# Context fed transposed from the host and split straight from SBUF, with the vector engine's drain order rearranged

A Trainium2 kernel in raw Bass, reviewed for correctness before it was run.

## The reference

~~~python
import numpy as np
import jax
import jax.numpy as jnp
def _softmax(x, axis=-1):
    return jax.nn.softmax(x, axis=axis)
def _gelu(x):
    return jax.nn.gelu(x, approximate=True)
def _silu(x):
    return jax.nn.silu(x)
def _sigmoid(x):
    return jax.nn.sigmoid(x)
def _layernorm(x, axis=-1, eps=1e-05):
    m = jnp.mean(x, axis=axis, keepdims=True)
    v = jnp.var(x, axis=axis, keepdims=True)
    return (x - m) / jnp.sqrt(v + eps)
def _scatter_add(tgt, idx, src, axis=0):
    return tgt.at[idx].add(src)
def _segment_sum(src, seg, n):
    return jax.ops.segment_sum(src, seg, n)
kernel_name = 'mk_xattn_ffn_d1_seqx_r4_0defcc'
def setup_inputs(seed: int=0):
    np.random.seed(seed)
    _w = jnp.asarray
    def _rec_inputs():
        import jax
        import jax.numpy as jnp
        _rk = jax.random.key(seed)
        x = 7.22e-05 + 1 * jax.random.normal(jax.random.fold_in(_rk, 1), (64, 128, 256), jnp.float32)
        _lenS = 128 - jax.random.randint(jax.random.fold_in(_rk, 7), (64,), 0, max(1, 128 // 4) + 1, jnp.int32)
        _lenS2 = 128 - jax.random.randint(jax.random.fold_in(_rk, 8), (64,), 0, max(1, 128 // 4) + 1, jnp.int32)
        _ctx_768P = jax.random.normal(jax.random.fold_in(_rk, 11), (64, 16, 192), jnp.float32)
        _ctx_768c = jax.random.dirichlet(jax.random.fold_in(_rk, 511), 0.3 * jnp.ones((16,), jnp.float32), (64, 128))
        _ctx_768t = jnp.einsum('bsk,bkd->bsd', _ctx_768c, _ctx_768P)
        _ctx_768t = _ctx_768t * jax.lax.rsqrt(jnp.mean(jnp.square(_ctx_768t)) + 1e-12) * 0.953939
        ctx_768 = -0.000191848 + 0.999787 * (_ctx_768t + 0.3 * jax.random.normal(jax.random.fold_in(_rk, 611), (64, 128, 192), jnp.float32))
        return (x, ctx_768)
    x, ctx_768 = _rec_inputs()
    def _L0_xattn_setup():
        import jax, jax.numpy as jnp
        import numpy as np
        HEADS = 16
        DIM_HEAD = 64
        QUERY_DIM = 256
        CONTEXT_DIM = 192
        INNER = HEADS * DIM_HEAD
        SCALE = DIM_HEAD ** (-0.5)
        key = jax.random.key(seed)
        ks = jax.random.split(key, 7)
        B, Sq, Skv = (4, 512, 512)
        x = jax.random.normal(ks[0], (B, Sq, QUERY_DIM), dtype=jnp.float32)
        context = jax.random.normal(ks[1], (B, Skv, CONTEXT_DIM), dtype=jnp.float32)
        w_q = jax.random.normal(ks[2], (QUERY_DIM, INNER), dtype=jnp.float32) / np.sqrt(QUERY_DIM)
        w_k = jax.random.normal(ks[3], (CONTEXT_DIM, INNER), dtype=jnp.float32) / np.sqrt(CONTEXT_DIM)
        w_v = jax.random.normal(ks[4], (CONTEXT_DIM, INNER), dtype=jnp.float32) / np.sqrt(CONTEXT_DIM)
        w_o = jax.random.normal(ks[5], (INNER, QUERY_DIM), dtype=jnp.float32) / np.sqrt(INNER)
        b_o = jax.random.normal(ks[6], (QUERY_DIM,), dtype=jnp.float32) * 0.02
        return {'x': x, 'context': context, 'w_q': w_q, 'w_k': w_k, 'w_v': w_v, 'w_o': w_o, 'b_o': b_o}
    _L0_xattn_all = _L0_xattn_setup()
    _L0_xattn_in = {k: v for k, v in _L0_xattn_all.items() if k in ('w_q', 'w_k', 'w_v', 'w_o', 'b_o')}
    del _L0_xattn_all
    def _L0_ffn_setup():
        import jax, jax.numpy as jnp
        import numpy as np
        B, T, D, H, E = (4, 512, 256, 512, 8)
        TOP_K = int(E * 0.25)
        key = jax.random.key(seed)
        ks = jax.random.split(key, 6)
        x = jax.random.normal(ks[0], (B, T, D), dtype=jnp.float32)
        gate = jax.random.normal(ks[1], (D, E), dtype=jnp.float32)
        W1 = jax.random.normal(ks[2], (E, D, H), dtype=jnp.float32) * D ** (-0.5)
        b1 = jnp.zeros((E, H), dtype=jnp.float32)
        W2 = jax.random.normal(ks[3], (E, H, D), dtype=jnp.float32) * H ** (-0.5)
        b2 = jnp.zeros((E, D), dtype=jnp.float32)
        return {'x': x, 'gate': gate, 'W1': W1, 'b1': b1, 'W2': W2, 'b2': b2}
    _L0_ffn_all = _L0_ffn_setup()
    _L0_ffn_in = {k: v for k, v in _L0_ffn_all.items() if k in ('gate', 'W1', 'b1', 'W2', 'b2')}
    del _L0_ffn_all
    return {'x': x, 'ctx_768': ctx_768, 'L0_xattn_w_q': _L0_xattn_in['w_q'], 'L0_xattn_w_k': _L0_xattn_in['w_k'], 'L0_xattn_w_v': _L0_xattn_in['w_v'], 'L0_xattn_w_o': _L0_xattn_in['w_o'], 'L0_xattn_b_o': _L0_xattn_in['b_o'], 'L0_ffn_gate': _L0_ffn_in['gate'], 'L0_ffn_W1': _L0_ffn_in['W1'], 'L0_ffn_b1': _L0_ffn_in['b1'], 'L0_ffn_W2': _L0_ffn_in['W2'], 'L0_ffn_b2': _L0_ffn_in['b2']}
def reference(x, ctx_768, L0_xattn_w_q, L0_xattn_w_k, L0_xattn_w_v, L0_xattn_w_o, L0_xattn_b_o, L0_ffn_gate, L0_ffn_W1, L0_ffn_b1, L0_ffn_W2, L0_ffn_b2):
    import jax
    import jax.numpy as jnp
    def _L0_xattn_ref(x, context, w_q, w_k, w_v, w_o, b_o):
        import jax, jax.numpy as jnp
        import numpy as np
        HEADS = 16
        DIM_HEAD = 64
        QUERY_DIM = 256
        CONTEXT_DIM = 192
        INNER = HEADS * DIM_HEAD
        SCALE = DIM_HEAD ** (-0.5)
        B, Sq, _ = x.shape
        Skv = context.shape[1]
        q = (x @ w_q).reshape(B, Sq, HEADS, DIM_HEAD).transpose(0, 2, 1, 3)
        k = (context @ w_k).reshape(B, Skv, HEADS, DIM_HEAD).transpose(0, 2, 1, 3)
        v = (context @ w_v).reshape(B, Skv, HEADS, DIM_HEAD).transpose(0, 2, 1, 3)
        sim = jnp.einsum('bhid,bhjd->bhij', q, k) * SCALE
        attn = jax.nn.softmax(sim, axis=-1)
        out = jnp.einsum('bhij,bhjd->bhid', attn, v)
        out = out.transpose(0, 2, 1, 3).reshape(B, Sq, INNER)
        return out @ w_o + b_o
    def _L0_ffn_ref(x, gate, W1, b1, W2, b2):
        import jax, jax.numpy as jnp
        import numpy as np
        B, T, D, H, E = (4, 512, 256, 512, 8)
        TOP_K = int(E * 0.25)
        raw_gate = jax.nn.softmax(jnp.einsum('btd,de->bte', x, gate), axis=-1)
        topk_scores, topk_idx = jax.lax.top_k(raw_gate, TOP_K)
        mask = jax.nn.one_hot(topk_idx, E, dtype=raw_gate.dtype).sum(axis=-2)
        gate_topk = mask * raw_gate
        gate_topk = gate_topk / jnp.maximum(gate_topk.sum(axis=-1, keepdims=True), 1e-12)
        h = jax.nn.relu(jnp.einsum('btd,edh->beth', x, W1) + b1[None, :, None, :])
        expert_out = jnp.einsum('beth,ehd->betd', h, W2) + b2[None, :, None, :]
        out = jnp.einsum('bte,betd->btd', gate_topk, expert_out)
        return out
    x = x + _L0_xattn_ref(_layernorm(x, axis=-1), ctx_768, L0_xattn_w_q, L0_xattn_w_k, L0_xattn_w_v, L0_xattn_w_o, L0_xattn_b_o)
    x = x + _L0_ffn_ref(_layernorm(x, axis=-1), L0_ffn_gate, L0_ffn_W1, L0_ffn_b1, L0_ffn_W2, L0_ffn_b2)
    return x
_drawn_inputs = setup_inputs
def setup_inputs(seed=0):
    import zlib
    import numpy as np
    out = dict(_drawn_inputs(seed))
    spreads = {'L0_ffn_b1': (0.0, 0.1), 'L0_ffn_b2': (0.0, 0.1)}
    factors = {}
    for name, (base, spread) in spreads.items():
        noise = np.random.default_rng([zlib.crc32(name.encode()), seed]).standard_normal(out[name].shape)
        drawn = base * np.exp(spread * noise) if base else spread * noise
        out[name] = jnp.asarray(drawn.astype(out[name].dtype))
    for name, factor in factors.items():
        out[name] = (out[name] * factor).astype(out[name].dtype)
    return out
~~~

## The kernel before

This version passed the check below.

Parts that the change does not touch are left out, as marked.

~~~python
from contextlib import ExitStack
import numpy as np
import concourse.bass as bass
from concourse import mybir
F32, F32R, I32, BF16 = mybir.dt.float32, mybir.dt.float32r, mybir.dt.int32, mybir.dt.bfloat16
ALU = mybir.AluOpType
ACT = mybir.ActivationFunctionType
AX = mybir.AxisListType
P = 128
HEAD = 64
EPS_LN = 1e-5
GUARD = 1e-12
TOP = 2
BIG = float(1 << 17)
EARLIER, PREV, CUR, NEXT = "earlier", "prev", "cur", "next"
class Signal:
    def __init__(self, sem, events, pairs):
        self.sem, self.events, self.pairs = sem, events, pairs
    def present(self, it):
        last = {EARLIER: self.pairs + 1, PREV: self.pairs, CUR: self.pairs - 1, NEXT: self.pairs - 2}
        first = {EARLIER: 2, PREV: 1, CUR: 0, NEXT: -1}
        return [name for name, of in self.events if first[of] <= it <= last[of]]
    def before(self, it):
        return sum(len(self.present(j)) for j in range(-1, it))
    def at(self, it, name):
# ... lines 26 to 29 left out
        return it * len(names) + (self.before(2) - 2 * len(names) + names.index(name) + 1)
def wait(engine, signal, it, name, back=0):
    value = signal.at(it, name)
    if isinstance(value, int):
        value -= back
        if value > 0:
            engine.wait_ge(signal.sem, value)
    else:
        engine.wait_ge(signal.sem, value - back)
def program(nc, x, ctx, w_q, w_k, w_v, w_o, b_o, gate, W1, b1, W2, b2, out):
    tokens, D = x.shape
    C = ctx.shape[1]
    INNER = w_q.shape[1]
    HEADS = INNER // HEAD
    E, _, H = W1.shape
    PAIRS = tokens // (2 * P)
    HALF = HEADS // 2
    CHUNKS = INNER // P
    SCALE = HEAD ** -0.5
    DC = D // P
    HC = H // P
    TILE = 2 * P
    REGION = tokens + TILE
    TILES = (TOP * tokens + E * (TILE - 1)) // TILE
    ROW = D + 1 + E
    assert C == P + HEAD and D == 2 * P and HEADS == 16 and PAIRS >= 4
    lists = nc.dram_tensor("lists", ((E + 1) * REGION, ROW), F32, kind="Internal").ap()
    A_SLOTS = [
        [("q10", CUR), ("k10", CUR), ("l0", EARLIER)],
        [("o0", PREV)],
        [("k11", CUR), ("q11", CUR)],
        [("f0", EARLIER), ("o1", PREV)],
        [("v10", CUR), ("v11", CUR), ("t0", NEXT), ("t1", NEXT)],
        [("q00", NEXT), ("k00", NEXT)],
        [("q01", NEXT), ("v00", NEXT)],
        [("y0", PREV), ("y1", PREV), ("k01", NEXT), ("v01", NEXT)],
    ]
    OUT_SLOTS = [
        [("k01", NEXT), ("v01", NEXT)],
        [("q10", CUR), ("k10", CUR), ("l0", EARLIER)],
        [("o0", PREV)],
        [("k11", CUR), ("q11", CUR), ("f0", EARLIER), ("o1", PREV)],
        [("v10", CUR), ("v11", CUR), ("t0", NEXT), ("t1", NEXT)],
        [],
        [("q00", NEXT), ("k00", NEXT), ("q01", NEXT), ("v00", NEXT)],
        [("y0", PREV), ("y1", PREV)],
    ]
    A_EVENTS = [e for slot in A_SLOTS for e in slot]
    A_BANKS = 4
    assert len(A_EVENTS) % A_BANKS == 0
    HI_EVENTS = [e for e in A_EVENTS if e[0][0] in "tqk"]
    UNITS = [(f"u{n}", CUR) for n in range(8)]
    LATE = [("u6", PREV), ("u7", PREV)] + [(f"u{n}", CUR) for n in range(6)]
    NEAR = [("u7", PREV)] + [(f"u{n}", CUR) for n in range(7)]
    VALUES = {1: ("w3", PREV), 3: ("w0", CUR), 5: ("w1", CUR), 7: ("w2", CUR)}
    LAST = {0: ("w2", PREV), 2: ("w3", PREV), 4: ("w0", CUR), 6: ("w1", CUR)}
    ex = ExitStack()
    with ex:
        def sem(name):
            return ex.enter_context(nc.semaphore(name))
        def signal(name, events):
            return Signal(sem(name), events, PAIRS)
        psum = [ex.enter_context(nc.psum_tensor(f"bank_{n}", [P, 512], F32))
                for n in ("a0", "a1", "a2", "a3", "s0", "s1", "t", "v")]
        bank_a, bank_s, bank_t, bank_v = psum[0:4], psum[4:6], psum[6], psum[7]
        def sb_in(stack):
            return lambda name, shape, dt=F32: stack.enter_context(nc.sbuf_tensor(name, shape, dt))
        keep = sb_in(ex)
        ident = keep("ident", [P, P])
        before = keep("before", [P, E, E])
        run = keep("run", [P, E])
        region0 = keep("region0", [P, E])
        RAWS = 5
        UNIT = 1024
        STEPS = 4
        SPARE = STEPS * 2 * ROW - 2 * UNIT
        stage = keep("stage", [P, RAWS * UNIT + SPARE])
        pad = keep("pad", [P, 2, ROW])
        STAGED = []
# ... lines 109 to 116 left out
        with ExitStack() as a:
# ... lines 118 to 162 left out
            slot = sb("slot", [P, 2, 2], I32)
            def wide(t, n):
                return t.rearrange("p (m o) -> p m o", o=1).to_broadcast([P, t.shape[1], n])
            w_hi, w_lo = sem("w_hi"), sem("w_lo")
            zeroed = sem("zeroed")
            x_in, c_in, r_in, x1_out = sem("x_in"), sem("c_in"), sem("r_in"), sem("x1_out")
            sent = sem("sent")
            a_full, a_done = signal("a_full", A_EVENTS), signal("a_done", A_EVENTS)
            a_hi = signal("a_hi", HI_EVENTS)
            s_full, s_low, s_exp = signal("s_full", UNITS), signal("s_low", UNITS), signal("s_exp", UNITS)
            s_inv, s_norm = signal("s_inv", NEAR), signal("s_norm", UNITS)
            t_full, t_copy = signal("t_full", LATE), signal("t_copy", LATE)
            v_full, v_hi = (signal(name, list(VALUES.values())) for name in ("v_full", "v_hi"))
            v_lo = signal("v_lo", list(LAST.values()))
            dve_step = signal("dve_step", [("g_neg", EARLIER)] + [(s, PREV) for s in ("bn2_0", "bn2_1", "agg2", "ln2")])
            route_step = signal("route_step", [(s, EARLIER) for s in (
                "g_best", "g_sum", "g_where", "g_inv", "g_one", "g_mask", "g_sel", "g_w", "p_pos", "p_one", "p_slot", "slot")])
            ln1_step = signal("ln1_step", [("bn1_0", NEXT), ("bn1_1", NEXT), ("agg1", NEXT), ("ln1", NEXT)])
            pool_step = signal("pool_step", [
                ("shift1", NEXT), ("rstd1", NEXT), ("ids", EARLIER), ("shift2", PREV), ("rstd2", PREV), ("xres", CUR)])
            copied = signal("copied", [("copied", EARLIER)])
            routed = signal("routed", [("routed", EARLIER)])
            g_exps = signal("g_exps", [("g_exp", EARLIER)])
            WEIGHTS = [([w_q[c * P:(c + 1) * P, :]], wq[0][:, c, :], wq[1][:, c, :]) for c in range(DC)]
            for w, d, d2 in ((w_k, wk, wk2), (w_v, wv, wv2)):
# ... lines 188 to 192 left out
            NW = len(WEIGHTS)
            Q_READY, K_READY, V_READY = DC, DC + 2, DC + 4
            WHEN = {(-1, 4): (0, Q_READY), (-1, 5): (Q_READY, K_READY), (-1, 6): (K_READY, V_READY),
# ... lines 196 to 199 left out
            def raw_of(n, like=None):
                raw = stage[:, n * UNIT:(n + 1) * UNIT] if n < RAWS else stage_more[:, n - RAWS, :]
                return raw.rearrange("p (c d) -> p c d", c=4) if like is not None and len(like.shape) == 3 else raw
            def iterations(engine, body):
                body(-1)
# ... lines 205 to 210 left out
                body(PAIRS + 1)
            def has(it, of):
                first, last = {EARLIER: (2, PAIRS + 1), PREV: (1, PAIRS), CUR: (0, PAIRS - 1), NEXT: (-1, PAIRS - 2)}[of]
                return not isinstance(it, int) or first <= it <= last
            def a_bank(it, name):
                here = a_full.present(it) if isinstance(it, int) else [n for n, _ in A_EVENTS]
                return bank_a[(a_full.before(it if isinstance(it, int) else 2) + here.index(name)) % A_BANKS]
            block = a.enter_context(nc.Block())
            @block.sync
            def _(sp):
                def load_x(it):
                    row = (it + 1) * (2 * P)
                    src = x[bass.ds(row, 2 * P), :].rearrange("(b p) d -> p b d", p=P)
                    sp.dma_start(xin[:, :, :], src).then_inc(x_in, 16)
                    cs = ctx[bass.ds(row, 2 * P), :].rearrange("(b p) d -> p b d", p=P)
                    sp.dma_start(cin[:, :, 0:C], cs).then_inc(c_in, 16)
                    sp.dma_start(cin[:, :, C:2 * P], cs[:, :, P:C]).then_inc(c_in, 16)
                load_x(-1)
                for n, (sources, hi, _) in enumerate(WEIGHTS):
                    rows_each = P // len(sources)
                    for k, src in enumerate(sources):
                        sp.dma_start(raw_of(n, hi)[k * rows_each:(k + 1) * rows_each], src).then_inc(w_raw[n], 16)
                sp.dma_start(bo[:, :], b_o.rearrange("(o d) -> o d", o=1).to_broadcast([P, D])).then_inc(const, 16)
                sp.dma_start(gate_sb[:, :, :], gate.rearrange("(c p) e -> p c e", p=P)).then_inc(const, 16)
                sp.wait_ge(made, 18)
                sp.dma_start(out[tokens:tokens + TILE, :].rearrange("(b p) d -> p b d", p=P),
                             pad[:, :, 0:D]).then_inc(x1_out, 16)
                def body(it):
                    if has(it, NEXT) and not (isinstance(it, int) and it < 0):
                        wait(sp, ln1_step, it - 1, "ln1")
                        wait(sp, a_full, it - 1, "q00")
                        load_x(it)
                    if has(it, PREV):
                        wait(sp, a_done, it, "o1")
                        dst = out[bass.ds((it - 1) * (2 * P), 2 * P), :].rearrange("(b p) d -> p b d", p=P)
                        sp.dma_start(dst, x1[:, :, :]).then_inc(x1_out, 16)
                    if has(it, CUR):
                        src = x[bass.ds(it * (2 * P), 2 * P), :].rearrange("(b p) d -> p b d", p=P)
                        sp.dma_start(xres[:, :, :], src).then_inc(r_in, 16)
                body(-1)
                body(0)
                for n, (src, dst, parts) in enumerate(STAGED[:RAWS]):
                    sp.wait_ge(w_lo, n + 1)
                    sp.dma_start(staged(n, parts), src).then_inc(stage_in[n], 16)
                body(1)
                with sp.Fori(2, PAIRS - 1) as it:
# ... lines 257 to 262 left out
            def _(pool):
                pool.memset(ident[:, :], 0.0).then_inc(made, 1)
                pool.memset(upper[:, :], 0.0).then_inc(made, 1)
                pool.memset(all_ones[:, :], 1.0).then_inc(made, 1)
# ... lines 267 to 347 left out
            def _(act):
                def prepare(first, last):
                    for n in range(first, last):
                        sources, hi, _ = WEIGHTS[n]
                        act.wait_ge(w_raw[n], 16 * len(sources))
                        act.activation(hi, raw_of(n, hi), ACT.Copy).then_inc(w_hi, 1)
                def copy_t(it, name, n):
                    wait(act, t_full, it, name)
                    act.activation(probt[:, n % 2, :, :], bank_t[:, :].rearrange("p (h q) -> p h q", h=4),
                                   ACT.Copy).then_inc(t_copy.sem, 1)
                def exps(it, n):
                    wait(act, s_low, it, f"u{n}")
                    for h in range(4):
                        e = act.activation(prob[:, n % 4, h, :], bank_s[n % 2][:, h * P:(h + 1) * P], ACT.Exp,
                                           bias=low[:, n % 4, h:h + 1], scale=-1.0,
                                           accum_out=total[:, n % 4, h:h + 1])
                    e.then_inc(s_exp.sem, 1)
                def hi_part(it, name):
                    wait(act, a_full, it, name)
                    src = a_bank(it, name)
                    kind, k = name[0], int(name[-1])
                    if kind == "t":
                        last = act.activation(xt[0][:, :, k * P:(k + 1) * P],
                                              src[:, :].rearrange("p (c t) -> p c t", c=DC + 2), ACT.Copy)
                    elif kind == "q":
                        last = act.activation(qt[0][:, int(name[1]), 2 * k:2 * k + 2, :],
                                              src[:, :].rearrange("p (c t) -> p c t", c=2), ACT.Copy, scale=-SCALE)
                    else:
                        for side in range(2):
                            part = slice(side * HEAD, (side + 1) * HEAD)
                            last = act.activation(
                                kt[0][part, int(name[1]), :, 2 * k:2 * k + 2, side, :],
                                src[part, :].rearrange("p (c b t) -> p b c t", c=2, b=2), ACT.Copy)
                    last.then_inc(a_hi.sem, 1)
                def hi_out(it, name):
                    wait(act, v_full, it, name)
                    g, b = int(name[1]) // 2, int(name[1]) % 2
                    act.activation(ot[0][:, b, 4 * g:4 * g + 4, :],
                                   bank_v[:, :].rearrange("p (c q) -> p c q", c=4), ACT.Copy).then_inc(v_hi.sem, 1)
                def body(it):
                    for n in range(8):
                        if isinstance(it, int) and (it, n) in WHEN:
                            prepare(*WHEN[it, n])
                        late, of = LATE[n]
                        if has(it, of):
                            copy_t(it, late, (n - 2) % 8)
                        if n == 2 and has(it, EARLIER):
                            wait(act, dve_step, it, "g_neg")
                            for b in range(2):
                                last = act.activation(g_exp[:, b, :], g_log[:, b, :], ACT.Exp, bias=g_neg[:, b:b + 1])
                            last.then_inc(g_exps.sem, 1)
                        if has(it, CUR):
                            exps(it, n)
                        for name, o in A_SLOTS[n]:
                            if (name, o) in HI_EVENTS and has(it, o):
                                hi_part(it, name)
                        if n == 0 and has(it, EARLIER):
                            wait(act, dve_step, it - 1, "ln2")
                            act.wait_ge(sent, (it - 2) * 64 + 16)
                            act.activation(rows[:, :, 0:D], xn2[:, :, :], ACT.Copy).then_inc(copied.sem, 1)
                        if n in VALUES and has(it, VALUES[n][1]):
                            hi_out(it, VALUES[n][0])
                iterations(act, body)
            @block.vector
            def _(dve):
                def prepare(first, last):
                    for n in range(first, last):
# ... lines 415 to 417 left out
                        if lo is None:
                            raw, hi = raw[HEAD:P], hi[HEAD:P]
                            lo = hi
                        dve.tensor_tensor(lo, raw, hi.bitcast(F32), ALU.subtract).then_inc(w_lo, 1)
                done, routes = dve_step.sem, route_step.sem
                steps = (ln1_step.sem, dve_step.sem)
# ... lines 424 to 431 left out
                    dve.reciprocal(inv[:, n % 4, :], total[:, n % 4, :]).then_inc(s_inv.sem, 1)
                def second_part(it, name):
                    src = a_bank(it, name)
                    kind, k = name[0], int(name[-1])
                    if (kind in "tqk"):
                        wait(dve, a_hi, it, name)
                    else:
                        wait(dve, a_full, it, name)
                    if kind == "t":
                        last = dve.tensor_tensor(xt[1][:, :, k * P:(k + 1) * P],
                                                 src[:, :].rearrange("p (c t) -> p c t", c=DC + 2),
                                                 xt[0][:, :, k * P:(k + 1) * P].bitcast(F32), ALU.subtract)
                    elif kind == "q":
                        g = int(name[1])
                        last = dve.scalar_tensor_tensor(qt[1][:, g, 2 * k:2 * k + 2, :],
                                                        src[:, :].rearrange("p (c t) -> p c t", c=2), -SCALE,
                                                        qt[0][:, g, 2 * k:2 * k + 2, :].bitcast(F32),
                                                        ALU.mult, ALU.subtract)
                    elif kind == "k":
                        for side in range(2):
                            part = slice(side * HEAD, (side + 1) * HEAD)
                            at = (part, int(name[1]), slice(None), slice(2 * k, 2 * k + 2), side, slice(None))
                            last = dve.tensor_tensor(kt[1][at], src[part, :].rearrange("p (c b t) -> p b c t", c=2, b=2),
                                                     kt[0][at].bitcast(F32), ALU.subtract)
                    elif kind == "v":
                        last = dve.tensor_copy(vv[:, int(name[1]), k, :], src[:, :])
                    elif kind == "o":
                        wait(dve, pool_step, it - 1, "xres")
                        if k == 0:
                            dve.wait_ge(x1_out, it * 16)
                        last = dve.tensor_tensor(x1[:, k, :], src[:, 0:D], xres[:, k, :], ALU.add)
                    elif kind == "y":
                        last = dve.tensor_copy(yt[:, k, :, :], src[:, 0:D].rearrange("p (c t) -> p c t", c=DC))
                    elif kind == "l":
                        last = dve.tensor_copy(g_log[:, :, :], src[:, 0:2 * E].rearrange("p (b e) -> p b e", b=2))
                    else:
                        base = run[:, :].rearrange("p (o e) -> p o e", o=1).to_broadcast([P, 2, E])
# ... lines 469 to 472 left out
                    last.then_inc(a_done.sem, 1)
                def low_out(it, name):
                    wait(dve, v_hi, it - 1 if name == "w2" else it, name)
                    g, b = int(name[1]) // 2, int(name[1]) % 2
                    dve.tensor_tensor(ot[1][:, b, 4 * g:4 * g + 4, :], bank_v[:, :].rearrange("p (c q) -> p c q", c=4),
                                      ot[0][:, b, 4 * g:4 * g + 4, :].bitcast(F32), ALU.subtract).then_inc(v_lo.sem, 1)
                def statistics(k, src):
                    for b in range(2):
                        dve.bn_stats(stats[:, k, b, :], src[:, b, :]).then_inc(steps[k], 1)
                def aggregate(k):
                    for b in range(2):
                        last = dve.bn_aggr(mean_var[:, k, b, :], stats[:, k, b, :])
                    last.then_inc(steps[k], 1)
                def normalise(it, k, src, dst):
                    wait(dve, pool_step, it, f"rstd{k + 1}")
                    for b in range(2):
# ... lines 489 to 531 left out
                def body(it):
                    for n in range(8):
                        if isinstance(it, int) and (it, n) in WHEN:
                            prepare(*WHEN[it, n])
                        if has(it, CUR):
                            lowest(it, n)
                        if n == 1 and has(it, NEXT):
                            wait(dve, ln1_step, it, "bn1_1")
                        if n == 4 and has(it, PREV):
                            after_step(it, "bn2_1")
                        name, of = NEAR[n]
                        if has(it, of):
                            inverse(it, name, (n - 1) % 8)
                        if n == 1 and has(it, NEXT):
                            aggregate(0)
                        if n == 4 and has(it, PREV):
                            aggregate(1)
                        if n in LAST and has(it, LAST[n][1]):
                            low_out(it, LAST[n][0])
                        made_in = it - 1 if n == 0 else it
                        for name, of in OUT_SLOTS[n]:
                            if has(made_in, of):
                                second_part(made_in, name)
                            if name == "f0" and has(it, EARLIER):
                                slots_of(it)
                        if n == 0 and has(it, NEXT):
                            dve.wait_ge(x_in, (it + 2) * 16)
                            statistics(0, xin)
                        if n == 1 and has(it, EARLIER):
                            gate_scores(it)
                        if n == 1 and has(it, NEXT):
                            normalise(it, 0, xin, [xn[:, 0, :], xn[:, 1, :]])
                        if n == 2 and has(it, EARLIER):
                            gate_top(it)
                            gate_weights(it)
                        if n == 3 and has(it, PREV):
                            wait(dve, a_done, it, "o1")
                            statistics(1, x1)
                        if n == 5 and has(it, PREV):
                            normalise(it, 1, x1, [xn2[:, b, :] for b in range(2)])
                iterations(dve, body)
            @block.tensor
            def _(pe):
                def three(dst, stat, move, start, stop):
                    for m, (s, r) in enumerate(((0, 1), (1, 0), (0, 0))):
                        last = pe.matmul(dst, stat[s], move[r], start=start and m == 0, stop=stop and m == 2)
                    return last
                def transposes(it, name, n):
                    wait(pe, s_norm, it - 1 if n >= 6 else it, name)
                    wait(pe, t_copy, it, name, 1)
                    for h in range(4):
                        last = pe.transpose(bank_t[:, h * P:(h + 1) * P], prob[:, n % 4, h, :], ident[:, :])
                    last.then_inc(t_full.sem, 1)
                def scores(it, n):
# ... lines 586 to 595 left out
                def values(it, name, n):
                    g, b = int(name[1]) // 2, int(name[1]) % 2
                    wait(pe, a_done, it if name == "w2" else it - 1, f"v{g}{b}")
                    wait(pe, t_copy, it, LATE[n][0])
                    wait(pe, v_lo, it, LAST[n - 1][0])
                    for head in range(HALF):
                        unit, h = head // 4, head % 4
                        side = slice((h % 2) * HEAD, (h % 2 + 1) * HEAD)
                        last = pe.matmul(bank_v[side, (head // 2) * P:(head // 2 + 1) * P],
                                         vv[:, g, b, head * HEAD:(head + 1) * HEAD], probt[:, unit, h, :],
                                         start=True, stop=True, skip_group_check=True)
                    last.then_inc(v_full.sem, 1)
                def product(it, name):
                    dst = a_bank(it, name)
                    kind, k = name[0], int(name[-1])
                    wait(pe, a_done, it, name, A_BANKS)
                    if kind == "t":
                        wait(pe, ln1_step, it, "ln1")
                        pe.wait_ge(c_in, (it + 2) * 32)
                        for c in range(DC):
                            pe.transpose(dst[:, c * P:(c + 1) * P], xn[:, k, c * P:(c + 1) * P], ident[:, :])
                        for c in range(2):
                            last = pe.transpose(dst[:, (DC + c) * P:(DC + c + 1) * P],
                                                cin[:, k, c * P:(c + 1) * P], ident[:, :])
                    elif kind == "q":
                        g = int(name[1])
                        if k == 0:
                            wait(pe, a_done, it if g == 0 else it - 1, "t1" if g == 0 else "q00")
                        for j in range(2):
                            col = slice((4 * g + 2 * k + j) * P, (4 * g + 2 * k + j + 1) * P)
                            for c in range(DC):
                                last = three(dst[:, j * 2 * P:(j + 1) * 2 * P], [wq[s][:, c, col] for s in range(2)],
                                             [xt[s][:, c, :] for s in range(2)], c == 0, c == DC - 1)
                    elif kind == "k":
                        g = int(name[1])
                        for j in range(2):
                            col = slice((4 * g + 2 * k + j) * P, (4 * g + 2 * k + j + 1) * P)
                            o = dst[:, j * 2 * P:(j + 1) * 2 * P]
                            pe.matmul(o, wk2[:, col], xt[1][:, DC + 1, :], start=True, stop=False)
                            pe.matmul(o, wk2[:, col], xt[0][:, DC + 1, :], start=False, stop=False)
                            last = three(o, [wk[s][:, col] for s in range(2)],
                                         [xt[s][:, DC, :] for s in range(2)], False, True)
                    elif kind == "v":
                        g = int(name[1])
                        col = slice(g * HALF * HEAD, (g + 1) * HALF * HEAD)
                        tok = slice(k * P, (k + 1) * P)
                        pe.matmul(dst[:, :], xt[1][:, DC + 1, tok], wv2[:, col], start=True, stop=False)
                        pe.matmul(dst[:, :], xt[0][:, DC + 1, tok], wv2[:, col], start=False, stop=False)
                        last = three(dst[:, :], [xt[s][:, DC, tok] for s in range(2)],
                                     [wv[s][:, col] for s in range(2)], False, True)
                    elif kind == "o":
                        wait(pe, v_lo, it, "w2" if k == 0 else "w3")
                        for c in range(CHUNKS):
                            last = three(dst[:, 0:D], [ot[s][:, k, c, :] for s in range(2)],
                                         [wo[s][:, c, :] for s in range(2)], c == 0, c == CHUNKS - 1)
                    elif kind == "y":
                        wait(pe, dve_step, it, "ln2")
                        for c in range(DC):
                            last = pe.transpose(dst[:, c * P:(c + 1) * P], xn2[:, k, c * P:(c + 1) * P], ident[:, :])
                    elif kind == "l":
                        wait(pe, a_done, it - 1, "y1")
# ... lines 657 to 660 left out
                    else:
# ... lines 662 to 666 left out
                        for b in range(2):
                            last = pe.matmul(dst[:, 2 * E:3 * E], all_ones[:, :], g_mask[:, b, :], start=b == 0,
                                             stop=b == 1, skip_group_check=True)
                    last.then_inc(a_full.sem, 1)
                def body(it):
                    for n in range(8):
# ... lines 673 to 695 left out
        with ExitStack() as stack:
            sb = sb_in(stack)
            SPAN = DC * H
            FULL = (TILES - 1) // STEPS * STEPS
# ... lines 700 to 719 left out
            end_of = one("end_of", E, dt=I32)
            def in_stage(first, *shape):
                view = stage[:, first:first + int(np.prod(shape))]
                names = "abc"[:len(shape)]
# ... lines 724 to 795 left out
            def _(pool):
# ... lines 797 to 801 left out
                for n in range(len(STAGED)):
                    if splitter(n)[0] == "pool":
                        pool.wait_ge(stage_hi, n + 1)
                        pool.tensor_tensor(part_of(n, 1), staged(n, STAGED[n][2]), part_of(n, 0).bitcast(F32),
                                           ALU.subtract).then_inc(stage_lo["pool"], 1)
                def add(j, u):
                    if not isinstance(j, int) or j > 1:
# ... lines 809 to 826 left out
            def _(act):
                for n, (_, _, parts) in enumerate(STAGED):
                    act.wait_ge(stage_in[n % RAWS], 16 * (n // RAWS + 1))
                    act.activation(part_of(n, 0), staged(n, parts), ACT.Copy).then_inc(stage_hi, 1)
                    m = n + RAWS - 2
                    if RAWS <= m < len(STAGED):
                        wait_split(act, n - 2)
                        act.dma_start(staged(m, STAGED[m][2]), STAGED[m][0]).then_inc(stage_in[m % RAWS], 16)
                def x_part(j, u):
                    act.wait_ge(x_full, j + 1)
                    act.activation(xst[0][:, u % 2, :, :], bank_x[u % 2][:, :].rearrange("p (c t) -> p c t", c=DC),
                                   ACT.Copy).then_inc(x_hi, 1)
                def set_weights(j, u):
                    e = act.value_load(weights_of[0:1, bass.ds(j, 1)], min_val=0, max_val=(E - 1) * SPAN)
                    for s in range(2):
                        act.activation(wst[s][u % 2], w1[s][:, bass.ds(e, SPAN)].bitcast(F32), ACT.Copy)
                    act.activation(bst[:, u % 2, :], b1t[:, bass.ds(e // (SPAN // HC), HC)], ACT.Copy).then_inc(w_set, 1)
                def weigh(j, u):
                    act.wait_ge(tagged, j + 1)
# ... lines 846 to 850 left out
                    last.then_inc(y_scaled, 1)
                def h_part(j, u, half):
                    act.wait_ge(h_relu, 2 * j + 1 + half)
                    at = slice(half * HC // 2, (half + 1) * HC // 2)
                    act.activation(hidt[0][:, u % 2, at, :], hid[:, at, :], ACT.Copy).then_inc(h_hi, 1)
                for n in range(len(STAGED) - RAWS, len(STAGED)):
                    wait_split(act, n)
# ... lines 858 to 875 left out
            def _(dve):
                def split(first, last):
                    for n in range(first, last):
                        if splitter(n)[0] == "dve":
                            dve.wait_ge(stage_hi, n + 1)
                            dve.tensor_tensor(part_of(n, 1), staged(n, STAGED[n][2]), part_of(n, 0).bitcast(F32),
                                              ALU.subtract).then_inc(stage_lo["dve"], 1)
                split(0, RAWS)
                t = iter(range(2, 99))
# ... lines 885 to 919 left out
                def x_part(j, u):
                    dve.wait_ge(x_hi, j + 1)
                    dve.tensor_tensor(xst[1][:, u % 2, :, :], bank_x[u % 2][:, :].rearrange("p (c t) -> p c t", c=DC),
                                      xst[0][:, u % 2, :, :].bitcast(F32), ALU.subtract).then_inc(x_lo, 1)
                def tags(j, u):
                    landed_from(dve, j, u)
# ... lines 926 to 928 left out
                    dve.tensor_copy(number[:, u, :], xs[:, u, :, D]).then_inc(tagged, 1)
                def relu(j, u, half):
                    dve.wait_ge(h_full, 2 * j + 1 + half)
                    due(dve, h_lo, 2 * j - 1 + half)
                    for k in range(2):
# ... lines 934 to 936 left out
                    last.then_inc(h_relu, 1)
                def h_part(j, u, half):
                    dve.wait_ge(h_hi, 2 * j + 1 + half)
                    at = slice(half * HC // 2, (half + 1) * HC // 2)
                    dve.tensor_tensor(hidt[1][:, u % 2, at, :], hid[:, at, :], hidt[0][:, u % 2, at, :].bitcast(F32),
                                      ALU.subtract).then_inc(h_lo, 1)
                def bias2(j, u):
                    e = dve.value_load(expert_of[0:1, bass.ds(j, 1)], min_val=0, max_val=E - 1)
# ... lines 945 to 969 left out
            def _(pe):
                def three(dst, stat, move, start, stop):
                    for m, (s, r) in enumerate(((0, 1), (1, 0), (0, 0))):
                        last = pe.matmul(dst, stat[s], move[r], start=start and m == 0, stop=stop and m == 2)
# ... lines 974 to 1016 left out
                pe.wait_ge(bias_in, 32)
                pe.transpose(bank_y[0][:, 0:E * HC], b1_rows[:, :], ident[0:E * HC, 0:E * HC]).then_inc(bias_full, 1)
                pe.wait_ge(table, 21)
                for n in range(len(STAGED) - 3, len(STAGED)):
                    wait_split(pe, n)
                tiles(pe, body)
def kernel(x, ctx_768, L0_xattn_w_q, L0_xattn_w_k, L0_xattn_w_v, L0_xattn_w_o, L0_xattn_b_o, L0_ffn_gate,
           L0_ffn_W1, L0_ffn_b1, L0_ffn_W2, L0_ffn_b2):
    import concourse.bacc as bacc
    from concourse.bass_utils import run_bass_kernel_spmd
    nc = bacc.Bacc("TRN2", target_bir_lowering=False, num_devices=1)
    B, S, D = x.shape
    given = {
        "x": np.ascontiguousarray(x).reshape(B * S, D),
        "ctx": np.ascontiguousarray(ctx_768).reshape(B * S, -1),
        "w_q": L0_xattn_w_q, "w_k": L0_xattn_w_k, "w_v": L0_xattn_w_v, "w_o": L0_xattn_w_o, "b_o": L0_xattn_b_o,
        "gate": L0_ffn_gate, "W1": L0_ffn_W1, "b1": L0_ffn_b1, "W2": L0_ffn_W2, "b2": L0_ffn_b2,
    }
    arrays = {f"in_{k}": np.ascontiguousarray(v) for k, v in given.items()}
    aps = [nc.dram_tensor(k, a.shape, mybir.dt.from_np(a.dtype), kind="ExternalInput").ap() for k, a in arrays.items()]
    out = nc.dram_tensor("out", (B * S + 2 * P, D), F32, kind="ExternalOutput").ap()
    program(nc, *aps, out)
    r = run_bass_kernel_spmd(nc, [arrays], core_ids=[0])
    return r.results[0]["out"][:B * S].reshape(B, S, D)
~~~

## The change

The host now passes the context as (192, tokens), so the kernel loads each pair's context already in the layout the K and V products need and drops the four PE transposes of it. ScalarE and VectorE make the high and low float32r parts straight from `cin`, with two new signals, `c_hi` and `c_lo`, ordering them against the loads and the products. VectorE's slots are rearranged as well: `q00` is drained one slot earlier, the second layer norm comes ahead of it, and the low part of the attention output follows the slot's first drain, so that PE banks are released sooner.

~~~diff
--- before.py
+++ after.py
@@ -37,9 +37,9 @@
     else:
         engine.wait_ge(signal.sem, value - back)
 def program(nc, x, ctx, w_q, w_k, w_v, w_o, b_o, gate, W1, b1, W2, b2, out):
     tokens, D = x.shape
-    C = ctx.shape[1]
+    C = ctx.shape[0]
     INNER = w_q.shape[1]
     HEADS = INNER // HEAD
     E, _, H = W1.shape
     PAIRS = tokens // (2 * P)
@@ -69,10 +69,10 @@
         [("q10", CUR), ("k10", CUR), ("l0", EARLIER)],
         [("o0", PREV)],
         [("k11", CUR), ("q11", CUR), ("f0", EARLIER), ("o1", PREV)],
         [("v10", CUR), ("v11", CUR), ("t0", NEXT), ("t1", NEXT)],
-        [],
-        [("q00", NEXT), ("k00", NEXT), ("q01", NEXT), ("v00", NEXT)],
+        [("q00", NEXT)],
+        [("k00", NEXT), ("q01", NEXT), ("v00", NEXT)],
         [("y0", PREV), ("y1", PREV)],
     ]
     A_EVENTS = [e for slot in A_SLOTS for e in slot]
     A_BANKS = 4
@@ -168,8 +168,9 @@
             x_in, c_in, r_in, x1_out = sem("x_in"), sem("c_in"), sem("r_in"), sem("x1_out")
             sent = sem("sent")
             a_full, a_done = signal("a_full", A_EVENTS), signal("a_done", A_EVENTS)
             a_hi = signal("a_hi", HI_EVENTS)
+            c_hi, c_lo = signal("c_hi", [("c", NEXT)]), signal("c_lo", [("c", NEXT)])
             s_full, s_low, s_exp = signal("s_full", UNITS), signal("s_low", UNITS), signal("s_exp", UNITS)
             s_inv, s_norm = signal("s_inv", NEAR), signal("s_norm", UNITS)
             t_full, t_copy = signal("t_full", LATE), signal("t_copy", LATE)
             v_full, v_hi = (signal(name, list(VALUES.values())) for name in ("v_full", "v_hi"))
@@ -221,11 +222,12 @@
                 def load_x(it):
                     row = (it + 1) * (2 * P)
                     src = x[bass.ds(row, 2 * P), :].rearrange("(b p) d -> p b d", p=P)
                     sp.dma_start(xin[:, :, :], src).then_inc(x_in, 16)
-                    cs = ctx[bass.ds(row, 2 * P), :].rearrange("(b p) d -> p b d", p=P)
-                    sp.dma_start(cin[:, :, 0:C], cs).then_inc(c_in, 16)
-                    sp.dma_start(cin[:, :, C:2 * P], cs[:, :, P:C]).then_inc(c_in, 16)
+                    cols = bass.ds(row, 2 * P)
+                    sp.dma_start(cin[:, 0, :], ctx[0:P, cols]).then_inc(c_in, 16)
+                    for half in range(2):
+                        sp.dma_start(cin[half * HEAD:(half + 1) * HEAD, 1, :], ctx[P:C, cols]).then_inc(c_in, 16)
                 load_x(-1)
                 for n, (sources, hi, _) in enumerate(WEIGHTS):
                     rows_each = P // len(sources)
                     for k, src in enumerate(sources):
@@ -236,10 +238,10 @@
                 sp.dma_start(out[tokens:tokens + TILE, :].rearrange("(b p) d -> p b d", p=P),
                              pad[:, :, 0:D]).then_inc(x1_out, 16)
                 def body(it):
                     if has(it, NEXT) and not (isinstance(it, int) and it < 0):
+                        wait(sp, c_lo, it - 1, "c")
                         wait(sp, ln1_step, it - 1, "ln1")
-                        wait(sp, a_full, it - 1, "q00")
                         load_x(it)
                     if has(it, PREV):
                         wait(sp, a_done, it, "o1")
                         dst = out[bass.ds((it - 1) * (2 * P), 2 * P), :].rearrange("(b p) d -> p b d", p=P)
@@ -366,10 +368,10 @@
                     wait(act, a_full, it, name)
                     src = a_bank(it, name)
                     kind, k = name[0], int(name[-1])
                     if kind == "t":
-                        last = act.activation(xt[0][:, :, k * P:(k + 1) * P],
-                                              src[:, :].rearrange("p (c t) -> p c t", c=DC + 2), ACT.Copy)
+                        last = act.activation(xt[0][:, 0:DC, k * P:(k + 1) * P],
+                                              src[:, 0:D].rearrange("p (c t) -> p c t", c=DC), ACT.Copy)
                     elif kind == "q":
                         last = act.activation(qt[0][:, int(name[1]), 2 * k:2 * k + 2, :],
                                               src[:, :].rearrange("p (c t) -> p c t", c=2), ACT.Copy, scale=-SCALE)
                     else:
@@ -400,8 +402,11 @@
                             exps(it, n)
                         for name, o in A_SLOTS[n]:
                             if (name, o) in HI_EVENTS and has(it, o):
                                 hi_part(it, name)
+                        if n == 4 and has(it, NEXT):
+                            act.wait_ge(c_in, (it + 2) * 48)
+                            act.activation(xt[0][:, DC:, :], cin[:, :, :], ACT.Copy).then_inc(c_hi.sem, 1)
                         if n == 0 and has(it, EARLIER):
                             wait(act, dve_step, it - 1, "ln2")
                             act.wait_ge(sent, (it - 2) * 64 + 16)
                             act.activation(rows[:, :, 0:D], xn2[:, :, :], ACT.Copy).then_inc(copied.sem, 1)
@@ -437,11 +442,11 @@
                         wait(dve, a_hi, it, name)
                     else:
                         wait(dve, a_full, it, name)
                     if kind == "t":
-                        last = dve.tensor_tensor(xt[1][:, :, k * P:(k + 1) * P],
-                                                 src[:, :].rearrange("p (c t) -> p c t", c=DC + 2),
-                                                 xt[0][:, :, k * P:(k + 1) * P].bitcast(F32), ALU.subtract)
+                        last = dve.tensor_tensor(xt[1][:, 0:DC, k * P:(k + 1) * P],
+                                                 src[:, 0:D].rearrange("p (c t) -> p c t", c=DC),
+                                                 xt[0][:, 0:DC, k * P:(k + 1) * P].bitcast(F32), ALU.subtract)
                     elif kind == "q":
                         g = int(name[1])
                         last = dve.scalar_tensor_tensor(qt[1][:, g, 2 * k:2 * k + 2, :],
                                                         src[:, :].rearrange("p (c t) -> p c t", c=2), -SCALE,
@@ -545,16 +550,22 @@
                         if n == 1 and has(it, NEXT):
                             aggregate(0)
                         if n == 4 and has(it, PREV):
                             aggregate(1)
-                        if n in LAST and has(it, LAST[n][1]):
-                            low_out(it, LAST[n][0])
+                        if n == 5 and has(it, PREV):
+                            normalise(it, 1, x1, [xn2[:, b, :] for b in range(2)])
                         made_in = it - 1 if n == 0 else it
-                        for name, of in OUT_SLOTS[n]:
+                        for k, (name, of) in enumerate(OUT_SLOTS[n]):
                             if has(made_in, of):
                                 second_part(made_in, name)
+                            if k == 0 and n in LAST and has(it, LAST[n][1]):
+                                low_out(it, LAST[n][0])
                             if name == "f0" and has(it, EARLIER):
                                 slots_of(it)
+                        if n == 4 and has(it, NEXT):
+                            wait(dve, c_hi, it, "c")
+                            dve.tensor_tensor(xt[1][:, DC:, :], cin[:, :, :], xt[0][:, DC:, :].bitcast(F32),
+                                              ALU.subtract).then_inc(c_lo.sem, 1)
                         if n == 0 and has(it, NEXT):
                             dve.wait_ge(x_in, (it + 2) * 16)
                             statistics(0, xin)
                         if n == 1 and has(it, EARLIER):
@@ -566,10 +577,8 @@
                             gate_weights(it)
                         if n == 3 and has(it, PREV):
                             wait(dve, a_done, it, "o1")
                             statistics(1, x1)
-                        if n == 5 and has(it, PREV):
-                            normalise(it, 1, x1, [xn2[:, b, :] for b in range(2)])
                 iterations(dve, body)
             @block.tensor
             def _(pe):
                 def three(dst, stat, move, start, stop):
@@ -610,14 +619,10 @@
                     kind, k = name[0], int(name[-1])
                     wait(pe, a_done, it, name, A_BANKS)
                     if kind == "t":
                         wait(pe, ln1_step, it, "ln1")
-                        pe.wait_ge(c_in, (it + 2) * 32)
                         for c in range(DC):
-                            pe.transpose(dst[:, c * P:(c + 1) * P], xn[:, k, c * P:(c + 1) * P], ident[:, :])
-                        for c in range(2):
-                            last = pe.transpose(dst[:, (DC + c) * P:(DC + c + 1) * P],
-                                                cin[:, k, c * P:(c + 1) * P], ident[:, :])
+                            last = pe.transpose(dst[:, c * P:(c + 1) * P], xn[:, k, c * P:(c + 1) * P], ident[:, :])
                     elif kind == "q":
                         g = int(name[1])
                         if k == 0:
                             wait(pe, a_done, it if g == 0 else it - 1, "t1" if g == 0 else "q00")
@@ -627,8 +632,10 @@
                                 last = three(dst[:, j * 2 * P:(j + 1) * 2 * P], [wq[s][:, c, col] for s in range(2)],
                                              [xt[s][:, c, :] for s in range(2)], c == 0, c == DC - 1)
                     elif kind == "k":
                         g = int(name[1])
+                        if name == "k00":
+                            wait(pe, c_lo, it, "c")
                         for j in range(2):
                             col = slice((4 * g + 2 * k + j) * P, (4 * g + 2 * k + j + 1) * P)
                             o = dst[:, j * 2 * P:(j + 1) * 2 * P]
                             pe.matmul(o, wk2[:, col], xt[1][:, DC + 1, :], start=True, stop=False)
@@ -1027,9 +1034,9 @@
     nc = bacc.Bacc("TRN2", target_bir_lowering=False, num_devices=1)
     B, S, D = x.shape
     given = {
         "x": np.ascontiguousarray(x).reshape(B * S, D),
-        "ctx": np.ascontiguousarray(ctx_768).reshape(B * S, -1),
+        "ctx": np.ascontiguousarray(np.ascontiguousarray(ctx_768).reshape(B * S, -1).T),
         "w_q": L0_xattn_w_q, "w_k": L0_xattn_w_k, "w_v": L0_xattn_w_v, "w_o": L0_xattn_w_o, "b_o": L0_xattn_b_o,
         "gate": L0_ffn_gate, "W1": L0_ffn_W1, "b1": L0_ffn_b1, "W2": L0_ffn_W2, "b2": L0_ffn_b2,
     }
     arrays = {f"in_{k}": np.ascontiguousarray(v) for k, v in given.items()}
~~~

## The check

The check is the build for the chip, then a run in the instruction-level simulator with its race detector on. The run must end, and the outputs must be finite and agree with the reference within bounds. The ways it can end:

A. it passes
B. a data race: two accesses to the same memory (SBUF, PSUM or DRAM) that nothing orders, a PSUM bank conflict among them
C. a semaphore race: a wait that different increments can meet, or an increment or clear that is not ordered with a wait and can change what the wait sees
D. deadlock or hang: instructions wait on each other for ever, whether the build finds the cycle, the simulator stops, or the run times out
E. NaN or inf turns up in an output or on the way
F. wrong values: finite, but they differ from the reference by more than the check allows
G. a read of memory that was never written or still holds another tile's data, or an access out of bounds
H. the build refuses the kernel: no space, an operand or instruction that the hardware rules do not allow, or a check of the builder such as low-precision accumulation
I. the chip stops the program with an error

## The review, before the run

**Layout.** Formerly chunk `c=1` of the transpose held features 128..191 twice, because `cin[:, :, C:2*P]` repeated `cs[:, :, P:C]`. Now `cin[:, 0, :]` takes `ctx[0:P, cols]`, and both 64-partition halves of `cin[..., 1, :]` take `ctx[P:C, cols]`. `xt[s][:, DC:, :]` therefore has the same contents. `C = ctx.shape[0]` is 192, so the assert holds. All 128 x 2 x 256 elements of `cin` are written. The last `row` is (PAIRS-1)*256, in bounds.

**`c_in` counts.** `load_x` makes three increments of 16, 48 per load. `load_x(-1)` is the first, so after `load_x(it)` the total is (it+2)*48, which is what ACT waits for. The next load waits for `c_lo` of the earlier trip, which follows ACT's wait, so no later DMA can fill an earlier count.

**`c_hi`, `c_lo` counts.** With one NEXT event, `at` gives 1 at it=-1 and it+2 in the loop. SP waits at it-1, which is always a trip that has the event.

**`cin` reuse.** Readers are ACT (copy) and DVE (subtract). DVE waits `c_hi`, then posts `c_lo`; SP's `wait(sp, c_lo, it - 1, "c")` covers both. `xin` is still guarded by `ln1`. The dropped `a_full` wait on `q00` protected only PE's reads of `cin`, which are gone.

**`xt[.., DC:, :]` reuse.** PE last reads the old pair in `v10`/`v11`, before `t0`, `t1`. ACT writes after `hi_part` has waited for `t1` in `a_full`. DVE writes after `c_hi`. ACT overwriting bytes that DVE read one trip before is ordered through `c_lo`, PE's `k00`, then `t1`.

**New `xt` reads.** `k00` waits `c_lo`. It is the first K or V product of the pair on PE, so `v00`, `k01`, `v01`, `k10`, `k11`, `v10`, `v11` follow in program order.

**Transposes.** `t` writes and reads only `0:D` of its bank, so no unwritten PSUM is read. `last` is set inside the loop.

**`a_done` order.** The drain order is q10,k10,l0,o0,k11,q11,f0,o1,v10,v11,t0,t1,q00,k00,q01,v00,y0,y1,k01,v01, the same as `A_EVENTS`. The lag of four banks stays right.

**`low_out` after the first drain (deadlock).** Each of slots 0, 2, 4, 6 has a non-empty `OUT_SLOTS`, so the call is never lost, and it sits outside the `has(made_in, of)` test.
- Slot 0: `k01` (PE slot 7) precedes w2's consumers in slot 1.
- Slot 2: `o0` needs only `v_lo` of w2, posted in slot 0. w3 is needed by `o1` and by the values of slot 3.
- Slot 4: `v10` needs the bank of `k11`. w0 is needed in slot 5.
- Slot 6: `k00` needs the bank of `v11` and `c_lo`. w1 is needed in slot 7.

None of the drained products needs the `v_lo` that now follows it.

**`q00` in slot 5.** PE needs `t1` done and the bank of `v10`, both from DVE slot 4. ACT's `exps(it, 5)` needs `lowest(it, 5)`, which comes first. The u3 transposes need the inverse from slot 4. On trip -1 the K weights are prepared at the top of slot 5, ahead of this drain. `qt` group 0 is overwritten only after PE has issued `q00`, past the scores of u0 to u3.

**`normalise` of `x1`.** It keeps its place after `inverse`; slot 5 had no drains before. The order of `ln2` in `dve_step` is unchanged.

**Build.** Two more semaphores and no new SBUF. The column `bass.ds` has precedent in `w1[s][:, bass.ds(e, SPAN)]`. DMA rows are 1 KiB contiguous. DVE's two SBUF inputs both start at partition 0.

**Numerics.** The same fp32 values get the same high/low split.

**Least trust:** the moved `low_out` and `q00` drains, since PE's slot body and Pool's order are not shown. A wait there on a later DVE slot would close a cycle.

A 0.90, B 0.03, C 0.01, D 0.03, E 0.003, F 0.01, G 0.004, H 0.01, I 0.003
Forecast: A

## The result

The version passed the check. It also gave the right result on a Trainium2 chip.

## An earlier try

An earlier version of this change failed with a data race:

~~~text
RaceCondition: Single-core race (core 0)
WRITE(ot_l) without proper synchronization with prior op WRITE(ot_l) which is DVE instruction #2357, but this WRITE is only synchronized with DVE instructions through #2352.
Prior Instruction I-1502 : DVE TensorTensor wait:S[v_hi]>=127 out=[dt.float32r@ot_l_set+512:[[2048, 128], [1, 512]]] in=[dt.float32@bank_v_set:[[512, 128], [1, 512]], dt.float32@ot_h_set+512:[[2048, 128], [1, 512]]] op=AluOpType.subtract  update:S[v_lo]++1
Current Instruction I-1504 : DVE TensorTensor wait:S[v_hi]>=127 out=[dt.float32r@ot_l_set+512:[[2048, 128], [1, 512]]] in=[dt.float32@bank_v_set:[[512, 128], [1, 512]], dt.float32@ot_h_set+512:[[2048, 128], [1, 512]]] op=AluOpType.subtract  update:S[v_lo]++1
~~~

From that version to this one:

~~~diff
--- before.py
+++ after.py
@@ -545,34 +545,28 @@
                         if n == 4 and has(it, PREV):
                             after_step(it, "bn2_1")
                         name, of = NEAR[n]
                         if has(it, of):
                             inverse(it, name, (n - 1) % 8)
                         if n == 1 and has(it, NEXT):
                             aggregate(0)
                         if n == 4 and has(it, PREV):
                             aggregate(1)
-                        if n in (2, 6) and has(it, LAST[n][1]):
-                            low_out(it, LAST[n][0])
                         if n == 5 and has(it, PREV):
                             normalise(it, 1, x1, [xn2[:, b, :] for b in range(2)])
                         made_in = it - 1 if n == 0 else it
-                        for name, of in OUT_SLOTS[n]:
+                        for k, (name, of) in enumerate(OUT_SLOTS[n]):
                             if has(made_in, of):
                                 second_part(made_in, name)
+                            if k == 0 and n in LAST and has(it, LAST[n][1]):
+                                low_out(it, LAST[n][0])
                             if name == "f0" and has(it, EARLIER):
                                 slots_of(it)
-                            if name == "v10" and has(it, LAST[4][1]):
-                                low_out(it, LAST[4][0])
-                            if name == "k01" and has(it, LAST[0][1]):
-                                low_out(it, LAST[0][0])
-                        if n == 0 and not has(it - 1, NEXT) and has(it, LAST[0][1]):
-                            low_out(it, LAST[0][0])
                         if n == 4 and has(it, NEXT):
                             wait(dve, c_hi, it, "c")
                             dve.tensor_tensor(xt[1][:, DC:, :], cin[:, :, :], xt[0][:, DC:, :].bitcast(F32),
                                               ALU.subtract).then_inc(c_lo.sem, 1)
                         if n == 0 and has(it, NEXT):
                             dve.wait_ge(x_in, (it + 2) * 16)
                             statistics(0, xin)
                         if n == 1 and has(it, EARLIER):
                             gate_scores(it)
~~~

## Which parts matter

Each of these was run through the same check:

- the change without its part at lines 404 to 443 (from `if n == 0 and has(it, EARLIER):`) of the kernel before: read memory that it had not written, or went out of bounds ("RuntimeError: Attempt to read data for psum tensor bank_a0 (id: 1) accessed memory that's partially uninitialized")
- the change without its part at lines 549 to 571 (from `if n in LAST and has(it, LAST[n][1]):`) of the kernel before: deadlocked ("DeadlockException: Deadlock detected! / simulate(): machine quiescent with 61 timeline(s) still parked — deadlock: /   core 0 I-1610: parked on DeviceAcquire { device: Engine { engine: PE, component: WAIT_STAGE }, role: OTHER, parts: DeviceParts { mask: 65535, mode: 0 } }")

## Why

**Context from DMA to products.** ACT waits `act.wait_ge(c_in, (it + 2) * 48)`. Each `load_x` posts three increments of 16, and with PAIRS = 8192 / 256 = 32 the loads serve trips -1 to 30. The last wait is 32 * 48 = 1536, the full sum. SP waits `wait(sp, c_lo, it - 1, "c")` before it overwrites `cin`. That wait covers both readers, because DVE posts `c_lo` only after `wait(dve, c_hi, it, "c")`.

**Reuse of `xt[.., DC:, :]`.** PE's last readers of the old context are `v10` and `v11`, which come before `t0` and `t1` in `A_SLOTS[4]`. ACT's slot 4 runs `hi_part`, with its `a_full` wait for `t1`, before the new copy. PE waits for `c_lo` at `k00`, the first K or V product of the pair.

**The poster of `c_lo`.** PE waits for value 1 at `k00` of trip -1. The only increment is DVE's subtract at the end of its slot 4. The second run with a part left out drops that subtract, so nothing can meet PE's wait. The run deadlocked, and the message shows an instruction parked for the wait stage of PE. It names no semaphore. The same part also holds the `low_out` move and at least the earlier placing of `normalise`, so their share is not separated.

**Narrowed transposes.** PE now writes only columns 0:256 of a `t` bank, so both readers must use `src[:, 0:D]`. The first run with a part left out restored the wide read on DVE and kept ACT's narrow one. It failed on partly unwritten `bank_a0`. That fits the count: `t0` is the first event of trip -1, so `a_bank` gives index 0. The part also removes ACT's `c_hi` copy, but the PSUM read is what the simulator reported first.

**Exactly one `low_out` per slot.** The earlier try decides this place. Its test `if name == "k01" and has(it, LAST[0][1])` stood outside `has(made_in, of)`, so it fired even on trips where `k01` itself was not drained. A fallback after the loop then fired again where `not has(it - 1, NEXT)`.

Both hold at it = 32. `has(31, NEXT)` is false, since NEXT ends at 30, and `w2` of PREV is still due. The report agrees: `v_hi` receives 3 increments in trip 0 and 4 in each of trips 1 to 31, so `w2` of trip 31 is number 3 + 31 * 4 = 127. Both instructions wait `S[v_hi]>=127` and write `ot_l_set+512`, which is g = 1, b = 0. The second write had no wait on the first, and it would also have posted a spare `v_lo`.

The present line, `if k == 0 and n in LAST and has(it, LAST[n][1])`, calls `low_out` once in each of slots 0, 2, 4 and 6, on the trips that have that slot's event. It does not depend on whether the drain is present, and none of the four lists is empty.

**Drain order.** The flattened `OUT_SLOTS`, starting at slot 1, still matches `A_EVENTS`, so the lag `A_BANKS` in `wait(pe, a_done, it, name, A_BANKS)` still names the right bank. The drain now placed before each `low_out` (`k01`, `o0`, `v10`, `k00`) needs no `v_lo` that follows it.

**Not settled.** PE's slot body and most of Pool's are left out above, so the absence of a cycle there rests on the passing run. Moving `q00`, `normalise` or `low_out` alone was not run. No timing is shown.

## On a chip

The result states that this version also gave the right values on a Trainium2 chip, which a simulator pass alone does not show. How many runs were made, and whether the kernel became faster, is not shown.

## The review in hindsight

The forecast was right. What decided it was following each dropped or new wait to the line that replaces it: `c_lo` for the reuse of `cin`, `t1` in `a_full` for the reuse of `xt`, and the narrowed `t` reads. "no unwritten PSUM is read" and "`k00` waits `c_lo`" are the couplings that the two runs with a part left out broke.

One point was left unsaid. On `low_out` the review says "the call is never lost, and it sits outside the `has(made_in, of)` test". That rules out a missing call but does not say that the call happens only once. Duplication was the fault of the earlier try, on the trip after the last pair. Here `k == 0` closes it, and counting the calls at it = 32 would have shown so.

The place it trusted least, the moved `low_out` and `q00` drains, includes the one the earlier try got wrong, though the review feared a cycle there rather than a repeated write.

## What to carry to other kernels

When a call is hung on an item of a schedule list, count its executions on the first and last trips, where some items are absent: it must run once on each trip that has its own event, neither lost nor repeated, and not at all on the other trips. When a producer is narrowed to part of a PSUM bank, narrow every reader of that result, on each engine. For each new signal, find every instruction that posts it before trusting any wait on it.
